# A change to a kernel

A Trainium2 kernel in raw Bass. Each change is traced through the code before it is run; then its result is given, and at the end why.

## The inputs

The reference program's inputs, by name, type and shape:

~~~text
x: float32 [8, 112, 256]
ctx_1024: float32 [8, 375, 256]
mask_BxS2_ff1: float32 [8, 375]
L0_xattn_Wq: float32 [256, 256]
L0_xattn_bq: float32 [256]
L0_xattn_Wk: float32 [256, 256]
L0_xattn_bk: float32 [256]
L0_xattn_Wv: float32 [256, 256]
L0_xattn_bv: float32 [256]
L0_xattn_Wo: float32 [256, 256]
L0_xattn_bo: float32 [256]
L0_ffn_Wg: float32 [256, 8]
L0_ffn_W1: float32 [8, 256, 1024]
L0_ffn_b1: float32 [8, 1024]
L0_ffn_W2: float32 [8, 1024, 256]
L0_ffn_b2: float32 [8, 256]
L1_xattn_Wq: float32 [256, 256]
L1_xattn_bq: float32 [256]
L1_xattn_Wk: float32 [256, 256]
L1_xattn_bk: float32 [256]
L1_xattn_Wv: float32 [256, 256]
L1_xattn_bv: float32 [256]
L1_ffn_W1: float32 [1024, 256]
L1_ffn_b1: float32 [1024]
L1_ffn_W2: float32 [256, 1024]
L1_ffn_b2: float32 [256]
L1_ffn_scale: float32 []
~~~

## The kernel

This version passes the check below. Parts that the changes do not touch are left out, as marked.

~~~python
from contextlib import ExitStack
import numpy as np
import concourse.bass as bass
from concourse import mybir
ALU = mybir.AluOpType
ACT = mybir.ActivationFunctionType
F32 = mybir.dt.float32
BF16 = mybir.dt.bfloat16
I32 = mybir.dt.int32
AX = mybir.AxisListType
P = 128
NB, S, D = 8, 112, 256
S2, KC = 375, 125
NKC = S2 // KC
DT = D // P
H, DK = 16, 16
E, F = 8, 1024
FT = F // P
CAP = NB * S // E
T = NB * S
EPS = 1e-5
PAIRS = 4
GROUPS = H // PAIRS
VW = DK + 1
RING = 4
SLOTS = 6
SCORE_STEPS = 3
SCORE_AT = {0: 0, 2: 1, 4: 2}
MAX_AT = {1: 0, 3: 1, 5: 2}
MAX_PARTS = (((0, 0, 375), (1, 0, 125)), ((1, 125, 375), (2, 0, 250)), ((3, 0, 375), (2, 250, 375)))
WEIGHTED_AT = {5: (0, 1, 2)}
SCORE_AT_LAST = {0: 0, 1: 1, 2: 2}
STRIPS = ((0, range(0, 2)), (1, range(2, 4)))
BANK_PAIRS = 3
PIPE = {
# ... lines 36 to 42 left out
FIRST_K = 1
LAST_FROM = NB - 2
LAST = {
# ... lines 46 to 62 left out
QW, QCHUNKS, FIRST_Q = 2 * S, NB // 2, 1
EARLY = {(-1, 2): [("V1", 0)], (-1, 4): [("NM0", 0)], (-1, 5): [("QX", 1)]}
MOVED = {(-1, 2): [("QX", 1)], (-1, 3): [("V1", 0)], (-1, 4): [("NM0", 0)]}
WARM = 10
FIRST_NORMS = {(-1, 0): (2, 3), (0, 4): (4, 5), (1, 4): (6, 7)}
GATHER_AHEAD = 2
AT_STEPS = NB + 5
FFN_AT = 9
NPAIR = NB // 2
FFN_STEPS = FFN_AT + 8
QS = 4
OQ = D // QS
def first_of(i):
    j = i - FFN_AT
    return {0: 0, 1: 1, 3: 2, 5: 3}.get(j)
def second_of(i):
    j = i - FFN_AT
    return {2: 0, 4: 1, 6: 2, 7: 3}.get(j)
COPY_BY_VECTOR = NB - 2
CTX_BEFORE_EXPERTS = 7
CTX_AFTER_FIRST_UP = 1
CTX_BEHIND_FOLD = 1
CTX_IN_SECOND = {0: 1, 1: 1}
CTX_BANKS = (2, 3, 6, 7)
ROW_PARTS = ((0, 1), (1, 2), (2, 4), (4, E))
PART_OF = [n for n, (lo, hi) in enumerate(ROW_PARTS) for _ in range(lo, hi)]
def steps():
    for i in range(-1, NB + 1):
        for u in range(SLOTS):
            yield i, u
def blocks_of(step):
    return [divmod(2 * step + x, NKC) for x in range(2)]
def score_at(i):
    return (SCORE_AT_LAST if i == NB - 1 else SCORE_AT) if 0 <= i < NB else {}
# ... lines 97 to 110 left out
def weighted_in(i, u):
    return WEIGHTED_AT.get(u, ()) if 0 <= i < NB - 1 else ()
def combined_in(i):
    return {0: (1, 2), 4: (6, 7)}.get(i, (i + 2,) if i < 4 else ())
def norm_orders():
    moments = [(1, 0), (1, 1)]
    rows = [(1, 0), (1, 1)]
# ... lines 118 to 130 left out
MOMENTS, ROWS_DONE = norm_orders()
def build(nc, A):
    out = A["out"]
    with ExitStack() as ctx:
        def sb(name, shape, dt=F32):
            return ctx.enter_context(nc.sbuf_tensor(name, shape, dt))
        def sem(name):
            return ctx.enter_context(nc.semaphore(name))
        xg_dram = nc.dram_tensor("expert_in_dram", (2 * T, D), F32).ap()
        even_dram = nc.dram_tensor("even_rows_dram", (NB, 4, D), F32).ap()
        u_dram = nc.dram_tensor("x_by_odd_rows_dram", (NPAIR, 4, 2 * S), F32).ap()
        eo_dram = nc.dram_tensor("expert_out_dram", (T, D), F32).ap()
        ctxT = sb("ctxT", [P, DT, NB * S2])
        xres = sb("xres", [S, NB, D])
# ... lines 145 to 147 left out
        ident = sb("ident", [P, P])
# ... lines 149 to 152 left out
        fb1col = sb("fb1col", [P, FT])
# ... lines 154 to 161 left out
        heads = sb("heads", [P, 3 * DT * S2 + DT * 2 * T + 2 * PAIRS * 4 * S])
        at = [0]
        def cut(region, n):
            a = at[0]
            at[0] += n
            assert at[0] <= region.shape[1], (at[0], region.shape)
            return region[:, a:a + n]
# ... lines 169 to 171 left out
        def weights(b, step):
            return pT[step if b < NB - 1 else step % 2]
        at[0] = 0
        w_at1 = cut(heads, 2 * DT * D).rearrange("p (w k e) -> p w k e", w=2, k=DT)
        bq_wide = cut(heads, DT * S).rearrange("p (k s) -> p k s", k=DT)
        w1f = cut(heads, DT * F).rearrange("p (k f) -> p k f", k=DT)
        w2f = cut(heads, FT * D).rearrange("p (f o) -> p f o", f=FT)
        hid = [cut(heads, FT * S).rearrange("p (f s) -> p f s", f=FT) for _ in range(2)]
        evenq = cut(heads, NB * D).rearrange("p (b o) -> p b o", b=NB)
        odd2 = cut(heads, 2 * DT * 32).rearrange("p (n k j) -> p n k j", n=2, k=DT)
        wv_at1 = w_in[:, 0]
        unread = sb("unread", [1, 1])
        vones = [sb(f"vones{n}", [P, NKC, H, VW]) for n in range(2)]
        ctxU = sb("ctxU", [P, 4 * S])
        cc = sb("cc", [S, D])
# ... lines 187 to 216 left out
        late = ring[:, :, :].rearrange("p a n -> p (a n)")
        at[0] = 0
        wqk = cut(late, DT * D).rearrange("p (k e) -> p k e", k=DT)
# ... lines 220 to 223 left out
        maskr = cut(late, NB * S2).rearrange("p (b k) -> p b k", b=NB)
        assert at[0] <= ring.shape[2]
        sc = [cut(late, S2) for _ in range(2)]
        pr = [cut(late, S2) for _ in range(2)]
        pT1 = [cut(late, NKC * S).rearrange("p (c s) -> p c s", c=NKC) for _ in range(2)]
        sm1 = cut(late, 4 * NB).rearrange("p (b j) -> p b j", j=4)
        gT = [cut(late, FT * 2 * S).rearrange("p (f s) -> p f s", f=FT) for _ in range(2)]
        vT = [cut(late, 2 * S) for _ in range(2)]
        evp = [cut(late, D) for _ in range(2)]
        uT = [cut(late, S) for _ in range(2)]
        ubc = [cut(late, 4 * 2 * S).rearrange("p (j s) -> p j s", j=4) for _ in range(2)]
        outs = [cut(late, D) for _ in range(2)]
        scale_t = sb("scale_t", [P, 1])
        ps = ctx.enter_context(nc.psum_tensor("ps", [P, 8, 512], F32))
        def bank(n):
            return ps[:, n, :] if n < 8 else ps[:, 2 * (n - 8):2 * (n - 7), :]
        SPARE = (6, 7)
        filled = [sem(f"bank{n}_filled") for n in range(8)] + [sem(f"tile_pair{n}_filled") for n in range(BANK_PAIRS)]
        drained = [sem(f"bank{n}_drained") for n in range(8)] + [sem(f"tile_pair{n}_drained") for n in range(BANK_PAIRS)]
        fills, drains = [0] * (8 + BANK_PAIRS), [0] * (8 + BANK_PAIRS)
        place = {}
        def filled_at(key):
            n, c, _ = place[key]
            return filled[n], c
        def drained_at(key):
            n, _, c = place[key]
            return drained[n], c
# ... lines 251 to 283 left out
        xb2_ready = sem("x_plus_b2_ready")
# ... lines 285 to 288 left out
        zeros_ready = sem("even_rows_zeroed")
        evp_ready = sem("even_rows_permuted")
        odd_ready = sem("odd_rows_ready")
        ld_even = [sem(f"even_rows_loaded{b}") for b in range(NB)]
        pre_ready = sem("first_layer_sums_ready")
        gelu_ready = sem("gelu_ready")
        stored = [sem(f"out_stored{n}") for n in range(2)]
        dve = sem("dve_step")
        acts = sem("act_step")
        pools = sem("pool_step")
        block = ctx.enter_context(nc.Block())
        @block.tensor
        def _(pe):
            def open_bank(key, n, fill=1):
                if drains[n]:
                    pe.wait_ge(drained[n], drains[n])
                fills[n] += fill
                drains[n] += 1
                place[key] = (n, fills[n], drains[n])
                return bank(n)
            def read(key):
                pe.wait_ge(*drained_at(key))
            ring_bank = [0]
            def next_bank(banks):
                ring_bank[0] += 1
                return banks[ring_bank[0] % len(banks)]
            spare = list(SPARE)
            def transpose_x(key, b, n):
                o = open_bank((key, b), n)[:, 0:DT * S].rearrange("p (k s) -> p k s", k=DT)
                for k in range(DT):
                    mm = pe.transpose(o[:, k, :], xn[:, b, k * P:(k + 1) * P], ident[0:S, 0:S])
                mm.then_inc(filled[n], 1)
            def project_k(b, ms, banks=SPARE):
                pe.wait_ge(ld_ctx[b], 16)
                for m in ms:
                    n = next_bank(banks)
                    o = open_bank(("K", b, m), n)
                    for k in range(DT):
                        mm = pe.matmul(o[:, 0:S2], w_in[:, 1, k, m * P:(m + 1) * P],
                                       ctxT[:, k, b * S2:(b + 1) * S2], start=k == 0, stop=k == DT - 1)
                    mm.then_inc(filled[n], 1)
            def turn_x(c, banks=SPARE):
                pe.wait_ge(xn_ready, ROWS_DONE[1, 2 * c + 1])
                n = next_bank(banks)
                o = open_bank(("XT1", c), n)[:, 0:DT * QW].rearrange("p (k s) -> p k s", k=DT)
                for x in range(2):
                    for k in range(DT):
                        mm = pe.transpose(o[:, k, x * S:(x + 1) * S], xn[:, 2 * c + x, k * P:(k + 1) * P],
                                          ident[0:S, 0:S])
                mm.then_inc(filled[n], 1)
            def project_q(c, ms, banks=SPARE):
                read(("XT1", c))
                for m in ms:
                    n = next_bank(banks)
                    o = open_bank(("Q", c, m), n)
                    for k in range(DT):
                        mm = pe.matmul(o[:, 0:QW], w_in[:, 0, k, m * P:(m + 1) * P],
                                       xT[:, k, c * QW:(c + 1) * QW], start=k == 0, stop=k == DT - 1)
                    mm.then_inc(filled[n], 1)
            def values(b, c):
                n = next_bank(SPARE)
                o = open_bank(("V", b, c), n)
                for k in range(DT):
                    mm = pe.matmul(o[0:KC, 0:D], ctxT[:, k, b * S2 + c * KC:b * S2 + (c + 1) * KC],
                                   w_in[:, 2, k, :], start=k == 0, stop=k == DT - 1)
                mm.then_inc(filled[n], 1)
            tiles_opened = [0]
            def open_tiles(key, strips):
                n = 8 + tiles_opened[0] % BANK_PAIRS
                tiles_opened[0] += 1
                if drains[n]:
                    pe.wait_ge(drained[n], drains[n])
                fills[n] += 1
                drains[n] += 1
                place[key + (strips,)] = (n, fills[n], drains[n])
            def tile(key, j):
                return bank(2 * (place[key + (j // 2,)][0] - 8) + j % 2)
# ... lines 366 to 527 left out
            def expert_rows(e):
                n = 6 + e % 2
                pe.wait_ge(xe_loaded[PART_OF[e]], 16)
                transpose_x("XE", e, n)
            def expert_up(e):
                read(("XE", e))
                pe.wait_ge(ld_ring[e % RING], 32 * (e // RING + 1))
                for half in range(2):
                    n = 2 * (e % 2) + half
                    o = open_bank(("UP", e, half), n)
                    for f in range(4):
                        ft = 4 * half + f
                        for k in range(DT):
                            mm = pe.matmul(o[:, f * S:(f + 1) * S], w1e[e % RING][:, k, ft * P:(ft + 1) * P],
                                           xT[:, k, e * S:(e + 1) * S], start=k == 0, stop=k == DT - 1)
                    mm.then_inc(filled[n], 1)
            def expert_down(e):
                n = 4 + e % 2
                read(("UP", e, 0))
                read(("UP", e, 1))
                o = open_bank(("DN", e), n)
                for ft in range(FT):
                    mm = pe.matmul(o[0:S, 0:D], hid[e % 2][:, ft, :], w2e[e % RING][:, ft, :],
                                   start=ft == 0, stop=ft == FT - 1)
                mm.then_inc(filled[n], 1)
# ... lines 553 to 584 left out
            def attend(stage, b):
                s = b % 2
                if stage == 0:
                    pe.wait_ge(xn_ready, ROWS_DONE[3, b])
                    transpose_x("XT3", b, 0)
                elif stage == 1:
                    if b == 0:
                        read("WQK")
                        read("WQKB")
                    read(("XT3", b))
                    o = open_bank(("QK", b), 1)
                    for m in range(DT):
                        for k in range(DT):
                            pe.matmul(o[:, m * S:(m + 1) * S], wqk[:, k, m * P:(m + 1) * P],
                                      xT[:, k, b * S:(b + 1) * S], start=k == 0, stop=k == DT - 1)
                    for k in range(DT):
                        mm = pe.matmul(o[0:S, 2 * S:2 * S + 1], xT[:, k, b * S:(b + 1) * S],
                                       qk_bias[:, DT + k:DT + k + 1], start=k == 0, stop=k == DT - 1)
                    mm.then_inc(filled[1], 1)
                elif stage == 2:
                    read(("QK", b))
                    o = open_bank(("S1", b), 2 + s)
                    for k in range(DT):
                        mm = pe.matmul(o[0:S, 0:S2], qkT[s][:, k, :], ctxT[:, k, b * S2:(b + 1) * S2],
                                       start=k == 0, stop=k == DT - 1)
                    mm.then_inc(filled[2 + s], 1)
                elif stage == 3:
                    pe.wait_ge(exp_ready, b + 1)
                    o = open_bank(("PT", b), 4)
                    for c in range(NKC):
                        mm = pe.transpose(o[0:KC, c * S:(c + 1) * S], pr[s][0:S, c * KC:(c + 1) * KC],
                                          ident[0:S, 0:S])
                    mm.then_inc(filled[4], 1)
                elif stage == 4:
                    read(("PT", b))
                    for c in range(NKC):
                        read(("CV", NKC * b + c))
                    o = open_bank(("O1", b), 6)
                    for c in range(NKC):
                        mm = pe.matmul(o[0:S, 0:D], pT1[s][0:KC, c, :], ctxV[0:KC, NKC * b + c, :],
                                       start=c == 0, stop=c == NKC - 1)
                    mm.then_inc(filled[6], 1)
                elif stage == 5:
                    pe.wait_ge(xn_ready, ROWS_DONE[4, b])
                    transpose_x("XT4", b, 7)
            def by_odd_rows(p):
                for b in (2 * p, 2 * p + 1):
                    read(("XT4", b))
                n = 5
                o = open_bank(("U", p), n)
                for k in range(DT):
                    for x, b in enumerate((2 * p, 2 * p + 1)):
                        mm = pe.matmul(o[32 * x:32 * x + 4, 0:S], xT[:, k, b * S + 2:b * S + 10:2],
                                       xT[:, k, b * S:(b + 1) * S], start=k == 0, stop=k == DT - 1,
                                       skip_group_check=True)
                mm.then_inc(filled[n], 1)
# ... lines 641 to 653 left out
            def by_odd_of_hidden(p):
                s = p % 2
                pe.wait_ge(gelu_ready, FT * (p + 1))
                pe.wait_ge(odd_ready, 2 * (p + 1))
                n = 6
                o = open_bank(("LV", p), n)
                for k in range(DT):
                    for q in range(QS):
                        mm = pe.matmul(o[32 * q:32 * q + 32, 0:2 * S], odd2[:, s, k, :], gT[s][:, DT * q + k, :],
                                       start=k == 0, stop=k == DT - 1, skip_group_check=True)
                mm.then_inc(filled[n], 1)
            def second_layer(b):
                p, x = divmod(b, 2)
                n = 4 + x
                o = open_bank(("F2", b), n)
                for ft in range(FT):
                    pe.matmul(o[0:S, 0:D], gT[p % 2][:, ft, x * S:(x + 1) * S], w2f[:, ft, :],
                              start=ft == 0, stop=False)
            def second_low_rank(b):
                p, x = divmod(b, 2)
                read(("LV", p))
                pe.wait_ge(ld_even[b], 64)
                n = place["F2", b][0]
                pe.matmul(bank(n)[0:S, 0:D], vT[p % 2][:, x * S:(x + 1) * S], evenq[:, b, :],
                          start=False, stop=True).then_inc(filled[n], 1)
            for i in range(FFN_STEPS):
                for stage in (4, 2, 3, 1, 0):
                    if 0 <= i - stage < NB:
                        attend(stage, i - stage)
                project_context(CTX_IN_SECOND.get(i, 0), CTX_BANKS)
# ... lines 684 to 687 left out
                if first_of(i) is not None:
                    first_layer(first_of(i))
                if second_of(i) is not None:
                    p = second_of(i)
                    by_odd_of_hidden(p)
                    if p < NPAIR - 1:
                        second_layer(2 * p)
                        second_layer(2 * p + 1)
                        second_low_rank(2 * p)
                        second_low_rank(2 * p + 1)
                    else:
                        second_layer(2 * p)
                        second_low_rank(2 * p)
                        second_layer(2 * p + 1)
                        second_low_rank(2 * p + 1)
                if i - 4 == NB - 1:
                    attend(5, NB - 1)
        @block.scalar
        def _(act):
            n_act = [0]
            def step(ins):
                n_act[0] += 1
                ins.then_inc(acts, 1)
                act.wait_ge(acts, n_act[0])
            def full(key):
                n = place[key][0]
                act.wait_ge(*filled_at(key))
                return bank(n), drained[n]
            act.dma_start(bcol[:, :, :], A["bias_columns"]).then_inc(ld["bias"], 16)
            act.dma_start(w_in[:, 1, :, :], A["L0_xattn_Wk"].rearrange("(k p) n -> p k n", p=P)).then_inc(ld["wk"], 16)
            act.dma_start(w_in[:, 0, :, :], A["L0_xattn_Wq"].rearrange("(k p) n -> p k n", p=P)).then_inc(ld["wq"], 16)
            act.dma_start(w_in[:, 2, :, :], A["L0_xattn_Wv"].rearrange("(k p) n -> p k n", p=P)).then_inc(ld["wv"], 16)
            act.dma_start(w_in[:, 3, :, :], A["L0_xattn_Wo"].rearrange("(k p) n -> p k n", p=P)).then_inc(ld["wo"], 16)
            act.dma_start(wg[:, :, :], A["L0_ffn_Wg"].rearrange("(k p) n -> p k n", p=P)).then_inc(ld["wg"], 16)
            act.dma_start(browL0[:, :], A["L0_xattn_bo"].partition_broadcast(S)).then_inc(ld["rows"], 16)
            act.dma_start(b1col[:, :, :], A["L0_ffn_b1"]).then_inc(ld["b1"], 16)
            act.dma_start(fb1col[:, :], A["L1_ffn_b1"]).then_inc(ld["ffnb1"], 16)
            act.wait_ge(consts, 1)
            act.activation(unread[:, :], ident[0:1, 0:1], ACT.Exp)
            def copy_xT(key, b):
                o, free = full((key, b))
                act.activation(xT[:, :, b * S:(b + 1) * S], o[:, 0:DT * S].rearrange("p (k s) -> p k s", k=DT),
                               ACT.Copy).then_inc(free, 1)
            def place_k(b, ms):
                if b >= 3:
                    act.wait_ge(*filled_at(("ST", b - 3, SCORE_STEPS - 1, 1)))
                for m in ms:
                    o, free = full(("K", b, m))
                    act.activation(kt[b % 3][:, m, :], o[:, 0:S2], ACT.Identity, bias=bcol[:, 1, m:m + 1])\
                       .then_inc(free, 1)
            def place_q(c, ms):
                for m in ms:
                    o, free = full(("Q", c, m))
                    for a in range(2):
                        ins = act.activation(qz[:, m, a, c * QW:(c + 1) * QW], o[:, 0:QW], ACT.Identity,
                                             bias=bq_par[:, m, a:a + 1], scale=parity[:, a:a + 1])
                    ins.then_inc(free, 1)
            def copy_chunk(c):
                o, free = full(("XT1", c))
                act.activation(xT[:, :, c * QW:(c + 1) * QW], o[:, 0:DT * QW].rearrange("p (k s) -> p k s", k=DT),
                               ACT.Copy).then_inc(free, 1)
            def copy_v(b, c):
                if c == 0 and b >= 2:
                    act.wait_ge(pv_units, SCORE_STEPS * (b - 1))
                o, free = full(("V", b, c))
                act.activation(vones[b % 2][0:KC, c, :, 0:DK],
                               o[0:KC, 0:D].rearrange("p (h w) -> p h w", h=H), ACT.Copy).then_inc(free, 1)
# ... lines 755 to 760 left out
            def exps(b, step):
                if b == NB - 1 and step == 2:
                    act.wait_ge(pv_units, SCORE_STEPS * b + 1)
                elif b:
                    act.wait_ge(pv_units, SCORE_STEPS * (b - 1) + step + 1)
                for strips, js in STRIPS:
                    o, free = full(("ST", b, step, strips))
                    act.activation(weights(b, step)[0:KC, js.start:js.stop, :], o[0:KC, :, 0:2 * QW],
                                   ACT.Exp, scale=DK ** -0.5).then_inc(free, 1)
# ... lines 770 to 797 left out
            def copy_context_values(n):
                for _ in range(n):
                    t = chunks_done[0]
                    chunks_done[0] += 1
                    o, free = full(("CV", t))
                    act.activation(ctxV[0:KC, t, :], o[0:KC, 0:D], ACT.Copy).then_inc(free, 1)
# ... lines 804 to 811 left out
            def hidden(e):
                if e >= 2:
                    act.wait_ge(*filled_at(("DN", e - 2)))
                o, free = full(("UP", e, 0))
                for f in range(4):
                    ins = act.activation(hid[e % 2][:, f, :], o[:, f * S:(f + 1) * S], ACT.Relu,
                                         bias=b1col[:, e, f:f + 1])
                ins.then_inc(free, 1)
# ... lines 820 to 829 left out
            def attend(stage, b):
                s = b % 2
                if stage == 0:
                    copy_xT("XT3", b)
                elif stage == 1:
                    if b == 0:
                        act.wait_ge(*drained_at("WQKB"))
                    if b >= 2:
                        act.wait_ge(*drained_at(("S1", b - 2)))
                    o, free = full(("QK", b))
                    act.activation(tq[s][0:S, :], o[0:S, 2 * S:2 * S + 1], ACT.Identity, bias=bqbk[0:S, :])
                    for m in range(DT):
                        ins = act.activation(qkT[s][:, m, :], o[:, m * S:(m + 1) * S], ACT.Identity,
                                             bias=qk_bias[:, m:m + 1])
                    ins.then_inc(free, 1)
                elif stage == 2:
                    act.wait_ge(at_ready, b + 1)
                    if b >= 2:
                        act.wait_ge(*filled_at(("PT", b - 2)))
                    act.activation(pr[s][0:S, :], sc[s][0:S, :], ACT.Exp, bias=sm1[0:S, b, 1:2],
                                   scale=DK ** -0.5, accum_out=sm1[0:S, b, 2:3]).then_inc(exp_ready, 1)
                elif stage == 3:
                    o, free = full(("PT", b))
                    if b >= 2:
                        act.wait_ge(*filled_at(("O1", b - 2)))
                    act.activation(pT1[s][0:KC, :, :], o[0:KC, 0:NKC * S].rearrange("p (c s) -> p c s", c=NKC),
                                   ACT.Copy).then_inc(free, 1)
                elif stage == 5:
                    copy_xT("XT4", b)
                    act.wait_ge(xn_ready, ROWS_DONE[4, b])
                    if b >= 2:
                        act.wait_ge(even_written[s], 16 * (b // 2))
                    act.activation(evp[s][0:32, :].rearrange("p (q i) -> p q i", q=QS),
                                   xn[0:32, b, :].rearrange("p (i q) -> p q i", q=QS), ACT.Copy).then_inc(evp_ready, 1)
            def place_u(p):
                if p == 0:
                    act.wait_ge(ld["scale"], 16)
                if p >= 2:
                    act.wait_ge(u_written[p % 2], 32 * (p // 2))
                o, free = full(("U", p))
                for x in range(2):
                    rows = slice(32 * x, 32 * x + 4)
                    ins = act.activation(uT[p % 2][rows, :], o[rows, 0:S], ACT.Copy, scale=scale_t[rows, :])
                ins.then_inc(free, 1)
            def gelu(p):
                if p == 0:
                    act.wait_ge(ld["ffnb1"], 16)
                for ft in range(FT):
                    if ft % 2 == 0:
                        act.wait_ge(pre_ready, 4 * p + ft // 2 + 1)
                    act.activation(gT[p % 2][:, ft, :], gT[p % 2][:, ft, :], ACT.Gelu, bias=fb1col[:, ft:ft + 1])\
                       .then_inc(gelu_ready, 1)
            def place_v(p):
                o, free = full(("LV", p))
                if p >= 2:
                    act.wait_ge(*filled_at(("F2", 2 * p - 3)))
                act.activation(vT[p % 2][:, :], o[:, 0:2 * S], ACT.Copy).then_inc(free, 1)
            o, free = full("WQK")
            act.activation(wqk[:, :, :], o[:, 0:DT * D].rearrange("p (k e) -> p k e", k=DT), ACT.Copy)\
               .then_inc(free, 1)
            copy_context_values(CTX_BEHIND_FOLD)
            o, free = full("WQKB")
            act.activation(qk_bias[:, :], o[:, 0:2 * DT], ACT.Copy)
            act.activation(bqbk[0:S, :], o[0:S, 2 * DT:2 * DT + 1], ACT.Copy).then_inc(free, 1)
            copy_context_values(NB * NKC - chunks_done[0] - sum(CTX_IN_SECOND.values()))
            for i in range(FFN_STEPS):
# ... lines 896 to 910 left out
        def _(v):
            n_dve = [0]
            def step(ins):
                n_dve[0] += 1
                ins.then_inc(dve, 1)
                v.wait_ge(dve, n_dve[0])
            def full(key):
                n = place[key][0]
                v.wait_ge(*filled_at(key))
                return bank(n), drained[n]
            def drained_by_me(key):
                v.wait_ge(*drained_at(key))
            def moments(b):
                step(v.bn_stats(stats[:, b, :], xres[:, b, :]))
                step(v.bn_aggr(mv[:, b, :], stats[:, b, :]))
                v.tensor_scalar(veps[:, b:b + 1], mv[:, b, 1:2], EPS, None, ALU.add).then_inc(var_ready, 1)
            def normalise(norm, b):
                v.wait_ge(rstd_ready, MOMENTS[norm, b])
                v.tensor_scalar(xn[:, b, :], xres[:, b, :], mv[:, b, 0:1], rstd[:, b:b + 1],
                                ALU.subtract, ALU.mult).then_inc(xn_ready, 1)
# ... lines 931 to 938 left out
            def first_norms(group):
                for b in group:
                    moments(b)
                for b in group:
                    normalise(1, b)
# ... lines 944 to 953 left out
            def row_max(b, step):
                for strips, js in STRIPS:
                    o, free = full(("MX", b, step, strips))
                    js = slice(js.start, js.stop)
                    if step == 1:
                        top = mneg[:, b % 2, PAIRS:3 * PAIRS].rearrange("p (g j) -> p j g", j=PAIRS)[:, js, :]
                        v.tensor_reduce(top, o[0:S, :, 0:500].rearrange("p j (g k) -> p j g k", g=2), AX.X, ALU.max,
                                        negate=True).then_inc(free, 1)
                    else:
                        top = mneg[:, b % 2, PAIRS * MAX_PARTS[step][0][0]:][:, js]
                        v.tensor_reduce(mpart[:, step // 2, js], o[0:S, :, 375:500], AX.X, ALU.max, negate=True)
                        v.tensor_reduce(top, o[0:S, :, 0:375], AX.X, ALU.max, negate=True).then_inc(free, 1)
            def post(stage, b):
# ... lines 967 to 1034 left out
                elif stage == "D6":
                    v.tensor_tensor(small[:, 4:5], small[:, 3:4], small[:, 9:10], ALU.add)
                    step(v.tensor_scalar(small[:, 5:6], small[:, 3:4], float(CAP), None, ALU.is_le))
                    v.tensor_scalar(idx_put[:, b:b + 1], small[:, 4:5], small[:, 5:6], spill[:, b:b + 1],
                                    ALU.mult, ALU.add).then_inc(slots_ready, 1)
                    v.tensor_scalar(idx_get[:, b:b + 1], small[:, 3:4], small[:, 8:9], small[:, 5:6],
                                    ALU.add, ALU.mult)
# ... lines 1042 to 1053 left out
            v.wait_ge(ld["b1"], 16)
            v.wait_ge(*filled_at(("ST", NB - 1, SCORE_STEPS - 1, 1)))
            v.tensor_copy(bq_wide[:, :, :], bcol[:, 2, :].unsqueeze(2).broadcast_to([P, DT, S]))\
             .then_inc(bq_ready, 1)
            v.wait_ge(pv_units, SCORE_STEPS * NB)
            v.memset(evenq[:, :, :], 0.0).then_inc(zeros_ready, 1)
            v.memset(odd2[:, :, :, :], 0.0).then_inc(zeros_ready, 1)
            def finish(e):
                o, free = full(("DN", e))
                v.wait_ge(ld_b2[e % 2], 16 * (e // 2 + 1))
                if e >= 2:
                    v.wait_ge(eo_stored[e % 2], 16 * (e // 2))
                v.tensor_tensor(eo[e % 2][:, :], o[0:S, 0:D], b2row[e % 2][:, :], ALU.add).then_inc(free, 1)
            for e in range(E):
                if e >= 2:
                    v.wait_ge(*filled_at(("DN", e - 2)))
                o, free = full(("UP", e, 1))
                for f in range(4):
                    ins = v.tensor_scalar(hid[e % 2][:, 4 + f, :], o[:, f * S:(f + 1) * S],
                                          b1col[:, e, 4 + f:5 + f], 0.0, ALU.add, ALU.max)
                ins.then_inc(free, 1)
                if e:
                    finish(e - 1)
            finish(E - 1)
            def combine(b):
                v.wait_ge(got_rows[b], 16)
                step(v.scalar_tensor_tensor(xres[:, b, :], xn[:, b, :], gate[:, b:b + 1], xres[:, b, :],
                                            ALU.mult, ALU.add))
                moments(b)
            def attend(stage, b):
                s = b % 2
                if stage == 2:
                    o, free = full(("S1", b))
                    v.wait_ge(mask_ready, b + 1)
                    if b >= 2:
                        v.wait_ge(exp_ready, b - 1)
                    v.scalar_tensor_tensor(sc[s][0:S, :], o[0:S, 0:S2], tq[s][0:S, :], maskr[0:S, b, :],
                                           ALU.add, ALU.add).then_inc(free, 1)
                    drained_by_me(("S1", b))
                    step(v.tensor_reduce(sm1[0:S, b, 0:1], sc[s][0:S, :], AX.X, ALU.max, negate=True))
                    v.tensor_scalar(sm1[0:S, b, 1:2], sm1[0:S, b, 0:1], DK ** -0.5, None, ALU.mult)\
                     .then_inc(at_ready, 1)
                elif stage == 4:
                    v.wait_ge(exp_ready, b + 1)
                    step(v.reciprocal(sm1[0:S, b, 3:4], sm1[0:S, b, 2:3]))
                    o, free = full(("O1", b))
                    v.wait_ge(xbv_ready, b + 1)
                    v.scalar_tensor_tensor(xres[:, b, :], o[0:S, 0:D], sm1[0:S, b, 3:4], xres[:, b, :],
                                           ALU.mult, ALU.add).then_inc(free, 1)
                    drained_by_me(("O1", b))
                    moments(b)
            def add_rank_one_to_sums(p):
                s = p % 2
                if p >= 2:
                    v.wait_ge(*filled_at(("F2", 2 * p - 3)))
                v.wait_ge(ld_u[s], 16 * (p // 2 + 1))
                for n in range(4):
                    o, free = full(("F1", p, n))
                    for f in range(2):
                        for x in range(2):
                            even = (2 * p + x) * S + 1 + 2 * n
                            ins = v.scalar_tensor_tensor(gT[s][:, 2 * n + f, x * S:(x + 1) * S],
                                                         ubc[s][:, n, x * S:(x + 1) * S], xT[:, f, even:even + 1],
                                                         o[:, (2 * f + x) * S:(2 * f + x + 1) * S], ALU.mult, ALU.add)
                    ins.then_inc(free, 1)
                    drained_by_me(("F1", p, n))
                    v.sem_inc(pre_ready, 1)
            def odd_rows(b):
                p, x = divmod(b, 2)
                if b == 0:
                    v.wait_ge(ld["scale"], 16)
                    v.wait_ge(zeros_ready, 2)
                if p >= 2:
                    v.wait_ge(*filled_at(("LV", p - 2)))
                drained_by_me(("XT4", b))
                v.tensor_scalar(odd2[:, p % 2, :, 4 * x:4 * x + 4], xT[:, :, b * S + 10:b * S + 18:2], scale_t[:, :],
                                None, ALU.mult).then_inc(odd_ready, 1)
            def finish_ffn(b):
                o, free = full(("F2", b))
                v.wait_ge(xb2_ready, b + 1)
                if b >= 2:
                    v.wait_ge(stored[b % 2], 16 * (b // 2))
                v.tensor_tensor(outs[b % 2][0:S, :], o[0:S, 0:D], xres[:, b, :], ALU.add).then_inc(free, 1)
            combine(0)
            for i in range(FFN_STEPS):
                if 0 <= i - 5 < NB - 1:
                    normalise(4, i - 5)
                if i < NB:
                    normalise(3, i)
# ... lines 1143 to 1148 left out
                    normalise(4, NB - 1)
                if first_of(i) is not None:
                    for b in (2 * first_of(i), 2 * first_of(i) + 1):
                        odd_rows(b)
                    add_rank_one_to_sums(first_of(i))
                if second_of(i) is not None:
                    for b in (2 * second_of(i), 2 * second_of(i) + 1):
                        finish_ffn(b)
        @block.gpsimd
        def _(g):
            n_pool = [0]
            def step(ins):
                n_pool[0] += 1
                ins.then_inc(pools, 1)
                g.wait_ge(pools, n_pool[0])
            def root(norm, b):
                g.wait_ge(var_ready, MOMENTS[norm, b])
                g.tensor_tensor(rstd[:, b:b + 1], veps[:, b:b + 1], neghalf[:, b:b + 1], ALU.pow)\
                 .then_inc(rstd_ready, 1)
            def diagonal(ap, base, pattern, cm):
                step(g.affine_select(out=ap, in_=ap, compare_op=ALU.not_equal, fill=1.0, base=base,
                                     pattern=pattern, channel_multiplier=cm))
            step(g.memset(ident[:, :], 0.0))
            diagonal(ident[:, :], 0, [[-1, P]], 1)
            g.tensor_copy(identb[:, :], ident[:, :]).then_inc(consts, 1)
            step(g.memset(blocks[:, :], 1.0))
            step(g.affine_select(out=blocks[:, :], in_=blocks[:, :], compare_op=ALU.is_ge, fill=0.0, base=0,
# ... lines 1176 to 1190 left out
            def add_bo(b):
                g.wait_ge(xn_ready, ROWS_DONE[1, b])
                g.tensor_tensor(xres[:, b, :], xres[:, b, :], browL0[:, :], ALU.add).then_inc(xbo_ready, 1)
            plain = [0, 1]
            for i, u in steps():
# ... lines 1196 to 1221 left out
            def plus(b, r, s):
                g.tensor_tensor(xres[:, b, :], xres[:, b, :], browL1[:, r, :], ALU.add).then_inc(s, 1)
# ... lines 1224 to 1245 left out
        def _(sp):
            def wait_filled(key):
                sp.wait_ge(*filled_at(key))
            def kp_of(name, **kw):
                return A[name].rearrange("(k p) n -> p k n", p=P)
            def load_ctx(b):
                sp.dma_start(ctxT[:, :, b * S2:(b + 1) * S2],
                             A["ctxT"].rearrange("(k p) t -> p k t", p=P)[:, :, b * S2:(b + 1) * S2])\
                  .then_inc(ld_ctx[b], 16)
            def load_expert(e, parts=(0, 1)):
                n = e % RING
                if 0 in parts:
                    sp.dma_start(w1e[n], A["L0_ffn_W1"][e].rearrange("(k p) f -> p k f", p=P))\
                      .then_inc(ld_ring[n], 16)
                if 1 in parts:
                    sp.dma_start(w2e[n], A["L0_ffn_W2"][e].rearrange("(f p) o -> p f o", p=P))\
                      .then_inc(ld_ring[n], 16)
            def load_b2(e):
                sp.dma_start(b2row[e % 2][:, :], A["L0_ffn_b2"][e].partition_broadcast(S)).then_inc(ld_b2[e % 2], 16)
# ... lines 1265 to 1272 left out
            sp.dma_start(xg_dram[0:T].rearrange("(e c) d -> c e d", e=E),
                         eo[0][:, :].unsqueeze(1).broadcast_to([S, E, D])).then_inc(zeroed, 16)
            for b in range(2):
                load_b2(b)
# ... lines 1277 to 1292 left out
            sp.dma_start(w1f, A["L1_ffn_W1"].rearrange("(k p) f -> p k f", p=P)).then_inc(ld["ffnw"], 16)
            sp.dma_start(w2f, A["L1_ffn_W2"].rearrange("(f p) o -> p f o", p=P)).then_inc(ld["ffnw"], 16)
            for e in range(E):
                wait_filled(("DN", e))
                if e + RING < E:
                    load_expert(e + RING)
                if e == E - RING:
                    sp.dma_start(maskr[0:S, :, :].rearrange("p b k -> p (b k)"),
                                 A["mask"].partition_broadcast(S)).then_inc(ld["mask"], 16)
                sp.wait_ge(*drained_at(("DN", e)))
                if e + 2 < E:
                    load_b2(e + 2)
                sp.dma_start(eo_dram[e * CAP:(e + 1) * CAP, :], eo[e % 2][:, :]).then_inc(eo_stored[e % 2], 16)
            def spread_even_rows(b):
                s = b % 2
                sp.wait_ge(evp_ready, b + 1)
                sp.dma_start(even_dram[b], evp[s][9:17:2, :]).then_inc(even_written[s], 16)
                if b == 0:
                    sp.wait_ge(zeros_ready, 2)
                sp.wait_ge(even_written[s], 16 * (b // 2 + 1))
                for j in range(4):
                    sp.dma_start(evenq[4 * s + j:P:32, b, j * OQ:(j + 1) * OQ],
                                 even_dram[b, j].rearrange("(q i) -> q i", q=QS)).then_inc(ld_even[b], 16)
            def spread_u(p):
                s = p % 2
                sp.wait_ge(*drained_at(("U", p)))
                for x in range(2):
                    sp.dma_start(u_dram[p][:, x * S:(x + 1) * S], uT[s][32 * x:32 * x + 4, :])\
                      .then_inc(u_written[s], 16)
                sp.wait_ge(u_written[s], 32 * (p // 2 + 1))
                if p >= 2:
                    sp.wait_ge(pre_ready, 4 * (p - 1))
                sp.dma_start(ubc[s].rearrange("p j s -> p (j s)"),
                             u_dram[p].rearrange("j s -> (j s)").partition_broadcast(P)).then_inc(ld_u[s], 16)
            def store(b):
                sp.wait_ge(*drained_at(("F2", b)))
                sp.dma_start(out[b], outs[b % 2][0:S, :]).then_inc(stored[b % 2], 16)
            for p in range(NPAIR - 1):
                spread_even_rows(2 * p)
                spread_even_rows(2 * p + 1)
                spread_u(p)
            spread_even_rows(NB - 2)
            store(0)
            store(1)
            spread_even_rows(NB - 1)
            spread_u(NPAIR - 1)
            for b in range(2, NB):
                store(b)
            for n in range(2):
                sp.wait_ge(stored[n], 16 * NB // 2)
BIAS_COLUMNS = ("L0_xattn_bq", "L0_xattn_bk", "L1_xattn_bq", "L1_xattn_bk", "L0_xattn_bv")
BY_HEAD = ("L0_xattn_bq", "L0_xattn_bk")
HEAD_ROWS = np.arange(D).reshape(DT, 2, PAIRS, DK).transpose(0, 2, 1, 3).reshape(-1)
_INS = {
    "x": lambda v: v["x"],
    "ctxT": lambda v: v["ctx_1024"].reshape(NB * S2, D).T,
# ... lines 1349 to 1371 left out
def kernel(**inputs):
# ... lines 1373 to 1379 left out
    for name, lay in _INS.items():
        a = _np.ascontiguousarray(lay(given))
        arrays[f"in_{name}"] = a
        aps[name] = nc.dram_tensor(f"in_{name}", a.shape, _mybir.dt.from_np(a.dtype), kind="ExternalInput").ap()
    aps["out"] = nc.dram_tensor("out_dram", (NB, S, D), _mybir.dt.float32, kind="ExternalOutput").ap()
# ... lines 1385 to 1388 left out
~~~

## The check

Each version is built for the chip and then run in the instruction-level simulator with its race detector on. The run must end, and the outputs must be finite and agree with the reference within bounds. A version can fail by a data race, a semaphore race, a deadlock, NaN or inf, wrong values, a read of memory that it has not written, or a refusal by the build. The simulator fills memory that was never written with NaN and refuses most reads of bytes that still belong to an earlier tile.

## Change 1, to the kernel above

~~~diff
--- before.py
+++ after.py
@@ -70,11 +70,21 @@
 FFN_AT = 9
 NPAIR = NB // 2
 FFN_STEPS = FFN_AT + 8
+NTILES = T // P
 QS = 4
 OQ = D // QS
 def first_of(i):
     j = i - FFN_AT
     return {0: 0, 1: 1, 3: 2, 5: 3}.get(j)
+def tile_pieces(b):
+    first = b * S
+    cut = min(S, (first // P + 1) * P - first)
+    pieces = [(0, cut, first // P, first % P)]
+    if cut < S:
+        pieces.append((cut, S, first // P + 1, 0))
+    return pieces
+def tiles_behind(p):
+    return (0,) if p == 0 else (2 * p - 1, 2 * p)
 def second_of(i):
     j = i - FFN_AT
     return {2: 0, 4: 1, 6: 2, 7: 3}.get(j)
@@ -177,7 +187,9 @@
         w1f = cut(heads, DT * F).rearrange("p (k f) -> p k f", k=DT)
         w2f = cut(heads, FT * D).rearrange("p (f o) -> p f o", f=FT)
         hid = [cut(heads, FT * S).rearrange("p (f s) -> p f s", f=FT) for _ in range(2)]
-        evenq = cut(heads, NB * D).rearrange("p (b o) -> p b o", b=NB)
+        rest = heads[:, at[0] - 2 * FT * S:at[0]].rearrange("p (t o) -> p t o", t=NTILES)
+        vT = heads[:, 0:T]
+        evenq = cut(heads, NTILES * D).rearrange("p (t o) -> p t o", t=NTILES)
         odd2 = cut(heads, 2 * DT * 32).rearrange("p (n k j) -> p n k j", n=2, k=DT)
         wv_at1 = w_in[:, 0]
         unread = sb("unread", [1, 1])
@@ -227,12 +239,11 @@
         pr = [cut(late, S2) for _ in range(2)]
         pT1 = [cut(late, NKC * S).rearrange("p (c s) -> p c s", c=NKC) for _ in range(2)]
         sm1 = cut(late, 4 * NB).rearrange("p (b j) -> p b j", j=4)
-        gT = [cut(late, FT * 2 * S).rearrange("p (f s) -> p f s", f=FT) for _ in range(2)]
-        vT = [cut(late, 2 * S) for _ in range(2)]
+        gT = cut(late, FT * T).rearrange("p (f s) -> p f s", f=FT)
         evp = [cut(late, D) for _ in range(2)]
         uT = [cut(late, S) for _ in range(2)]
         ubc = [cut(late, 4 * 2 * S).rearrange("p (j s) -> p j s", j=4) for _ in range(2)]
-        outs = [cut(late, D) for _ in range(2)]
+        half_rows = sb("half_rows", [P, 2])
         scale_t = sb("scale_t", [P, 1])
         ps = ctx.enter_context(nc.psum_tensor("ps", [P, 8, 512], F32))
         def bank(n):
@@ -292,7 +303,9 @@
         ld_even = [sem(f"even_rows_loaded{b}") for b in range(NB)]
         pre_ready = sem("first_layer_sums_ready")
         gelu_ready = sem("gelu_ready")
-        stored = [sem(f"out_stored{n}") for n in range(2)]
+        half_rows_ready = sem("half_rows_ready")
+        ld_rest = [sem(f"residual_by_tiles{b}") for b in range(NB)]
+        stored = sem("out_stored")
         dve = sem("dve_step")
         acts = sem("act_step")
         pools = sem("pool_step")
@@ -659,22 +672,20 @@
                 o = open_bank(("LV", p), n)
                 for k in range(DT):
                     for q in range(QS):
-                        mm = pe.matmul(o[32 * q:32 * q + 32, 0:2 * S], odd2[:, s, k, :], gT[s][:, DT * q + k, :],
+                        mm = pe.matmul(o[32 * q:32 * q + 32, 0:2 * S], odd2[:, s, k, :], gT[:, DT * q + k, 2 * p * S:2 * (p + 1) * S],
                                        start=k == 0, stop=k == DT - 1, skip_group_check=True)
                 mm.then_inc(filled[n], 1)
-            def second_layer(b):
-                p, x = divmod(b, 2)
-                n = 4 + x
-                o = open_bank(("F2", b), n)
+            def second_layer(t):
+                n = 4 if t == 0 else 5 - t % 2
+                o = open_bank(("F2", t), n)
                 for ft in range(FT):
-                    pe.matmul(o[0:S, 0:D], gT[p % 2][:, ft, x * S:(x + 1) * S], w2f[:, ft, :],
-                              start=ft == 0, stop=False)
-            def second_low_rank(b):
-                p, x = divmod(b, 2)
-                read(("LV", p))
-                pe.wait_ge(ld_even[b], 64)
-                n = place["F2", b][0]
-                pe.matmul(bank(n)[0:S, 0:D], vT[p % 2][:, x * S:(x + 1) * S], evenq[:, b, :],
+                    pe.matmul(o[:, 0:D], gT[:, ft, t * P:(t + 1) * P], w2f[:, ft, :], start=ft == 0, stop=False)
+            def second_low_rank(t):
+                read(("LV", (t + 1) // 2))
+                for b in (t, t + 1):
+                    pe.wait_ge(ld_even[b], 64)
+                n = place["F2", t][0]
+                pe.matmul(bank(n)[:, 0:D], vT[:, t * P:(t + 1) * P], evenq[:, t, :],
                           start=False, stop=True).then_inc(filled[n], 1)
             for i in range(FFN_STEPS):
                 for stage in (4, 2, 3, 1, 0):
@@ -691,15 +702,14 @@
                     p = second_of(i)
                     by_odd_of_hidden(p)
                     if p < NPAIR - 1:
-                        second_layer(2 * p)
-                        second_layer(2 * p + 1)
-                        second_low_rank(2 * p)
-                        second_low_rank(2 * p + 1)
+                        for t in tiles_behind(p):
+                            second_layer(t)
+                        for t in tiles_behind(p):
+                            second_low_rank(t)
                     else:
-                        second_layer(2 * p)
-                        second_low_rank(2 * p)
-                        second_layer(2 * p + 1)
-                        second_low_rank(2 * p + 1)
+                        for t in tiles_behind(p):
+                            second_layer(t)
+                            second_low_rank(t)
                 if i - 4 == NB - 1:
                     attend(5, NB - 1)
         @block.scalar
@@ -877,16 +887,17 @@
                 for ft in range(FT):
                     if ft % 2 == 0:
                         act.wait_ge(pre_ready, 4 * p + ft // 2 + 1)
-                    act.activation(gT[p % 2][:, ft, :], gT[p % 2][:, ft, :], ACT.Gelu, bias=fb1col[:, ft:ft + 1])\
+                    pair = gT[:, ft, 2 * p * S:2 * (p + 1) * S]
+                    act.activation(pair, pair, ACT.Gelu, bias=fb1col[:, ft:ft + 1])\
                        .then_inc(gelu_ready, 1)
             def place_v(p):
+                if p == 0:
+                    act.wait_ge(half_rows_ready, 1)
                 o, free = full(("LV", p))
-                if p >= 2:
-                    act.wait_ge(*filled_at(("F2", 2 * p - 3)))
-                act.activation(vT[p % 2][:, :], o[:, 0:2 * S], ACT.Copy).then_inc(free, 1)
-            o, free = full("WQK")
-            act.activation(wqk[:, :, :], o[:, 0:DT * D].rearrange("p (k e) -> p k e", k=DT), ACT.Copy)\
-               .then_inc(free, 1)
+                for x in range(2):
+                    ins = act.activation(vT[:, (2 * p + x) * S:(2 * p + x + 1) * S], o[:, x * S:(x + 1) * S], ACT.Copy,
+                                         scale=half_rows[:, x:x + 1])
+                ins.then_inc(free, 1)
             copy_context_values(CTX_BEHIND_FOLD)
             o, free = full("WQKB")
             act.activation(qk_bias[:, :], o[:, 0:2 * DT], ACT.Copy)
@@ -1058,6 +1069,10 @@
             v.wait_ge(pv_units, SCORE_STEPS * NB)
             v.memset(evenq[:, :, :], 0.0).then_inc(zeros_ready, 1)
             v.memset(odd2[:, :, :, :], 0.0).then_inc(zeros_ready, 1)
+            for x in range(2):
+                rows = ident[:, :].rearrange("p (q r) -> p q r", q=QS)[:, :, 4 * x:4 * x + 4]
+                ins = v.tensor_reduce(half_rows[:, x:x + 1], rows, AX.XY, ALU.add)
+            ins.then_inc(half_rows_ready, 1)
             def finish(e):
                 o, free = full(("DN", e))
                 v.wait_ge(ld_b2[e % 2], 16 * (e // 2 + 1))
@@ -1104,15 +1119,13 @@
                     moments(b)
             def add_rank_one_to_sums(p):
                 s = p % 2
-                if p >= 2:
-                    v.wait_ge(*filled_at(("F2", 2 * p - 3)))
                 v.wait_ge(ld_u[s], 16 * (p // 2 + 1))
                 for n in range(4):
                     o, free = full(("F1", p, n))
                     for f in range(2):
                         for x in range(2):
                             even = (2 * p + x) * S + 1 + 2 * n
-                            ins = v.scalar_tensor_tensor(gT[s][:, 2 * n + f, x * S:(x + 1) * S],
+                            ins = v.scalar_tensor_tensor(gT[:, 2 * n + f, (2 * p + x) * S:(2 * p + x + 1) * S],
                                                          ubc[s][:, n, x * S:(x + 1) * S], xT[:, f, even:even + 1],
                                                          o[:, (2 * f + x) * S:(2 * f + x + 1) * S], ALU.mult, ALU.add)
                     ins.then_inc(free, 1)
@@ -1128,12 +1141,11 @@
                 drained_by_me(("XT4", b))
                 v.tensor_scalar(odd2[:, p % 2, :, 4 * x:4 * x + 4], xT[:, :, b * S + 10:b * S + 18:2], scale_t[:, :],
                                 None, ALU.mult).then_inc(odd_ready, 1)
-            def finish_ffn(b):
-                o, free = full(("F2", b))
-                v.wait_ge(xb2_ready, b + 1)
-                if b >= 2:
-                    v.wait_ge(stored[b % 2], 16 * (b // 2))
-                v.tensor_tensor(outs[b % 2][0:S, :], o[0:S, 0:D], xres[:, b, :], ALU.add).then_inc(free, 1)
+            def finish_ffn(t):
+                o, free = full(("F2", t))
+                for b in (t, t + 1):
+                    v.wait_ge(ld_rest[b], 16 * len(tile_pieces(b)))
+                v.tensor_tensor(rest[:, t, :], o[:, 0:D], rest[:, t, :], ALU.add).then_inc(free, 1)
             combine(0)
             for i in range(FFN_STEPS):
                 if 0 <= i - 5 < NB - 1:
@@ -1152,8 +1164,8 @@
                         odd_rows(b)
                     add_rank_one_to_sums(first_of(i))
                 if second_of(i) is not None:
-                    for b in (2 * second_of(i), 2 * second_of(i) + 1):
-                        finish_ffn(b)
+                    for t in tiles_behind(second_of(i)):
+                        finish_ffn(t)
         @block.gpsimd
         def _(g):
             n_pool = [0]
@@ -1310,9 +1322,11 @@
                 if b == 0:
                     sp.wait_ge(zeros_ready, 2)
                 sp.wait_ge(even_written[s], 16 * (b // 2 + 1))
+                tiles = slice(max(b - 1, 0), min(b + 1, NTILES))
                 for j in range(4):
-                    sp.dma_start(evenq[4 * s + j:P:32, b, j * OQ:(j + 1) * OQ],
-                                 even_dram[b, j].rearrange("(q i) -> q i", q=QS)).then_inc(ld_even[b], 16)
+                    sp.dma_start(evenq[4 * s + j:P:32, tiles, j * OQ:(j + 1) * OQ],
+                                 even_dram[b, j].rearrange("(q i) -> q i", q=QS).unsqueeze(1)
+                                 .broadcast_to([QS, tiles.stop - tiles.start, OQ])).then_inc(ld_even[b], 16)
             def spread_u(p):
                 s = p % 2
                 sp.wait_ge(*drained_at(("U", p)))
@@ -1324,22 +1338,22 @@
                     sp.wait_ge(pre_ready, 4 * (p - 1))
                 sp.dma_start(ubc[s].rearrange("p j s -> p (j s)"),
                              u_dram[p].rearrange("j s -> (j s)").partition_broadcast(P)).then_inc(ld_u[s], 16)
-            def store(b):
-                sp.wait_ge(*drained_at(("F2", b)))
-                sp.dma_start(out[b], outs[b % 2][0:S, :]).then_inc(stored[b % 2], 16)
-            for p in range(NPAIR - 1):
-                spread_even_rows(2 * p)
-                spread_even_rows(2 * p + 1)
+            def residual_to_tiles(b):
+                sp.wait_ge(xb2_ready, b + 1)
+                for lo, hi, t, row in tile_pieces(b):
+                    sp.dma_start(rest[row:row + hi - lo, t, :], xres[lo:hi, b, :]).then_inc(ld_rest[b], 16)
+            def store(t):
+                sp.wait_ge(*drained_at(("F2", t)))
+                sp.dma_start(out.rearrange("b s d -> (b s) d")[t * P:(t + 1) * P], rest[:, t, :]).then_inc(stored, 16)
+            for p in range(NPAIR):
+                for b in (2 * p, 2 * p + 1):
+                    spread_even_rows(b)
                 spread_u(p)
-            spread_even_rows(NB - 2)
-            store(0)
-            store(1)
-            spread_even_rows(NB - 1)
-            spread_u(NPAIR - 1)
-            for b in range(2, NB):
-                store(b)
-            for n in range(2):
-                sp.wait_ge(stored[n], 16 * NB // 2)
+                for b in (2 * p, 2 * p + 1):
+                    residual_to_tiles(b)
+            for t in range(NTILES):
+                store(t)
+            sp.wait_ge(stored, 16 * NTILES)
 BIAS_COLUMNS = ("L0_xattn_bq", "L0_xattn_bk", "L1_xattn_bq", "L1_xattn_bk", "L0_xattn_bv")
 BY_HEAD = ("L0_xattn_bq", "L0_xattn_bk")
 HEAD_ROWS = np.arange(D).reshape(DT, 2, PAIRS, DK).transpose(0, 2, 1, 3).reshape(-1)
~~~

### Trace

1. Hunks in diff order.
- Constants: `NTILES = T // P` = 896/128 = 7, plus `tile_pieces` and `tiles_behind`.
- `heads`: new views `rest` (a window back over `hid`) and `vT = heads[:, 0:T]`; `evenq` shrinks to 7*256 columns, so `odd2` starts 256 columns earlier.
- `late`: `gT` becomes one region of FT*T columns; the old `vT` and `outs` are gone; `half_rows` is a new [P, 2] tensor.
- Semaphores: `half_rows_ready`, `ld_rest[b]`, and one `stored`.
- Tensor engine: `by_odd_of_hidden` reads `gT` by column; `second_layer` and `second_low_rank` go by tile t in banks 4 and 5.
- Scalar engine: `gelu` goes by column, `place_v` uses two scaled copies, and the two statements on `"WQK"` are deleted.
- Vector: `half_rows` is built, one wait on F2 is removed, and `finish_ffn` goes by tile.
- Sync: `evenq` loads go to two tiles, `residual_to_tiles` is new, and stores go by tile.

2. Tile arithmetic.
- `tile_pieces(0)`: first 0, cut min(112, 128) = 112, giving one piece (0,112,0,0).
- `tile_pieces(1)`: first 112, cut 16, giving (0,16,0,112) and (16,112,1,0).
- b=4: first 448, next boundary 512, cut 64, giving (0,64,3,64) and (64,112,4,0).
- b=7: first 784, boundary 896, cut 112, giving one piece (0,112,6,16).
- Tile t covers rows 128t to 128t+127, which lie in batches t and t+1: tile 0 in batches 0 and 1, tile 3 (384 to 511) in batches 3 and 4, tile 6 in batches 6 and 7.
- `for b in (t, t + 1)` matches this.

3. Which tiles does each pair finish? `tiles_behind` gives (0), (1,2), (3,4), (5,6), which is 7 tiles. Pair 1 ends at column 448, and tile 2 ends at 384. Pair 3 ends at 896, and tile 6 ends at 896. `read(("LV", (t + 1) // 2))` gives 0, 1, 1, 2, 2, 3, 3, the pair that holds each tile's last column. Columns from an earlier pair were copied earlier on the same scalar queue, so the later drain count covers them.

4. Space in `heads`. `rest` is 2*8*112 = 1792 = 7*256 columns, so the rearrange divides evenly, and it lies exactly on the two `hid` buffers. `vT` takes 896 columns of `w_at1`'s 1024, and `evenq` starts where it did. Does anything overlap `odd2`? It moves inside the tail that `evenq` gave up, and its memset sits behind `v.wait_ge(pv_units, SCORE_STEPS * NB)`, as `evenq`'s does. That closes it.

5. Space in `late`. `gT` grows from 3584 to 7168, while `vT` (448) and `outs` (512) go, for a net growth of 2624 columns.
- After `assert at[0] <= ring.shape[2]` the cuts are sc 750, pr 750, pT1 672, sm1 32, gT 7168, evp 512, uT 224 and ubc 1792, which total 11900.
- A ring slot holds w1e (2048) and w2e (2048), so 4096 columns if nothing else is in it. The worst total is then 4096+11900 = 15996 against 16384.
- The ring's declaration is left out, but the assert in `cut` bounds it, and the estimate fits.
- `evp` now reaches into slot 3, which held expert 7's weights. The scalar engine writes it after XT4 fills, and the tensor engine issues those transposes after `expert_down(7)`. PSUM-writing matmuls complete in program order by the Trainium skill's TensorE page, so the weights have been read.

6. `half_rows`: `ident` viewed as [128, 4, 32] and sliced to [128, 4, 4], reduced over XY to [128, 1]. Partition p sums to 1 when p mod 32 lies in 4x..4x+3, which are the rows `odd2` gives batch x. Rows of the other half are scaled to 0, so in a mixed tile each column meets only its own batch's `evenq` rows `4*s+j`. `evenq` rows of batch b go to tiles b-1 and b: b=0 gives slice(0,1), b=3 gives slice(2,4), b=7 gives slice(6,7). Is `ident` written in time? `pv_units` follows tensor-engine work that uses it. The single increment sits on the second reduce, and `place_v` waits for 1; the Vector queue is strict FIFO, and the far-apart reader leaves no practical doubt.

7. Overwriting of `evenq` tile t by batches t and t+2: does it happen? Batch b touches tiles b-1 and b only, and even and odd batches use different partition groups (0-3 and 4-7 mod 32). Tile t gets batches t and t+1, which have opposite parity. They are disjoint.

8. `rest` loads overwrite `hid`. The sync engine issues them after `sp.wait_ge(*drained_at(("DN", e)))` for every e up to 7, which follows the last reads of `hid`. `store` waits for F2's drain. `finish_ffn` takes `bank` through `full`, with one PSUM operand and one SBUF operand, output in place at equal addresses. This is legal.

9. The deleted block on the scalar queue. Before the change it read `o, free = full("WQK")` and then `act.activation(wqk[:, :, :], ...).then_inc(free, 1)`. What went with it: the wait on the fill of `"WQK"`, the only printed write of `wqk`, and the increment of `drained[n]` for `"WQK"`. Is there a replacement? No added line in the diff names `wqk` or `"WQK"`. The scalar queue now runs `copy_context_values(CTX_BEHIND_FOLD)` and goes straight to `full("WQKB")`.

10. Who still depends on it? In the tensor engine's `attend(1, 0)`, under `if b == 0:`, the line `read("WQK")` is unchanged. It expands to `pe.wait_ge(drained[n], c)`, where c is the value of `drains[n]` after that bank was opened. Each earlier opening of bank n contributed one drain, so the semaphore stands at c-1 at most. Could a later drain on the same bank supply the missing one? A later `open_bank` on n first issues `pe.wait_ge(drained[n], drains[n])` with `drains[n]` >= c, so no later fill of that bank can happen, and no reader of it gets past its `filled` wait. The value c is unreachable.

11. Which wait is met first? The lines that open `"WQK"` and pick its bank are left out, as is `project_context`. If its bank is reused sooner (an expert or context bank), the tensor engine stops at that `open_bank`; otherwise it stops at i=1, stage 1, b=0, at `read("WQK")`. Either way it stops for ever. The scalar engine then waits for QK or an earlier fill, the Vector engine for S1, and sync for `evp_ready` in `spread_even_rows(0)`.

12. Does `wqk`, now without its copy, get read before the stop? Its only printed reader is the QK matmul, after `read("WQK")`, so that read is never issued. Such a read therefore does not come first.

13. Weighing: the tile rewrite (steps 2 to 8) holds on the printed lines. The deletion in step 9 removes one of the increments that `read("WQK")` counts, and step 10 leaves no other source on any schedule. The forecast is a hang with the tensor engine waiting on the drain of WQK's bank.

Verdict before the run: it deadlocks (chance of passing: 2 in 100).

### Result

The version deadlocked.

~~~text
DeadlockException: Deadlock detected!
simulate(): machine quiescent with 31 timeline(s) still parked — deadlock:
  core 0 I-2171: parked on SemWait { wait: SyncWait { sync_type: semaphore, id: 111, ant_name: Some("bank0_drained"), wait_mode: sem_ge_imm, wait_value: Some(8), wait_reg: None }, receive_overhead_ns: 29 }
  core 0 I-3140: parked on SemWait { wait: SyncWait { sync_type: semaphore, id: 100, ant_name: Some("bank0_filled"), wait_mode: sem_ge_imm, wait_value: Some(9), wait_reg: None }, receive_overhead_ns: 8 }
  core 0 I-4280: parked on SemWait { wait: SyncWait { sync_type: semaphore, id: 102, ant_name: Some("bank2_filled"), wait_mode: sem_ge_imm, wait_value: Some(11), wait_reg: None }, receive_overhead_ns: 11 }
  core 0 I-4815: parked on SemWait { wait: SyncWait { sync_type: semaphore, id: 155, ant_name: Some("variance_ready"), wait_mode: sem_ge_imm, wait_value: Some(22), wait_reg: None }, receive_overhead_ns: 35 }
[cut]
~~~

## Trying a fix

Steps 9 to 11 found it. The likely bank for WQK is 0: `transpose_x("XT3", b, 0)` must first see `bank0_drained` at 8, so `bank0_filled` never reaches 9. The `bank2_filled` 11 wait fits S1. The cut message names no engines. The deleted copy must return before the context copies.

~~~diff
--- before.py
+++ after.py
@@ -899,4 +899,7 @@
                                          scale=half_rows[:, x:x + 1])
                 ins.then_inc(free, 1)
+            o, free = full("WQK")
+            act.activation(wqk[:, :, :], o[:, 0:DT * D].rearrange("p (k e) -> p k e", k=DT), ACT.Copy)\
+               .then_inc(free, 1)
             copy_context_values(CTX_BEHIND_FOLD)
             o, free = full("WQKB")
~~~

The copy again writes `wqk` and supplies the missing drain, so bank 0 can be reopened and `read("WQK")` can pass. It adds no space and restores the old queue order. The remaining risk is that the tile rewrite now runs for the first time: its 16-per-piece counts on `ld_rest`, the reuse of `heads` by `vT` and `rest`, and left-out lines that order banks 4 and 5. The printed lines agree on these, so a pass is likely. Chance of passing: 88 in 100.

The patched version passed the check.

The run confirms that putting the `"WQK"` wait, copy and increment back lets the version finish with the tile rewrite in place; it was not run on a chip. The patch cures the fault: it restores both the data in `wqk` and the missing drain. It gives up only the deletion, and the printed lines show no other place to mend. That WQK uses bank 0 remains an inference about left-out lines.

## Why change 1 failed

The deciding rule comes from the kernel's own code: each `open_bank` adds one to `drains[n]`, and both `read(key)` and the next opening of that bank wait for that count. So every opening that is read by its key or followed by another opening of its bank needs its own drain increment, and an increment that answers another opening cannot stand in for it.

Before the change, the scalar engine's activation into `wqk` wrote the data and supplied that increment in one statement. A chip would be harmed too: the debugging page of the Trainium skill lists an unsatisfiable semaphore wait as a cause of hangs (not run).

The trace in hindsight. The forecast was right. Steps 9 and 10 decided it and hold. The result bears on the doubt of step 11, which left open where the tensor engine stops: it is likely the earlier reopening of the bank, before `read("WQK")` is reached. Steps 10 and 11 rested on the left-out opening of WQK, step 5 on the left-out shape of `ring`. Step 6 closed the order of `half_rows` with "no practical doubt", which is a guess; the patched version carries the same `half_rows` code, and the simulator accepts it.

To carry over. When a rewrite of one helper also deletes statements next to it, list each wait, write and increment they held, and search for the remaining waits that count that increment, including the reopening of the same PSUM bank.
